# A change to a kernel

A Trainium2 kernel in raw Bass for eight cores. Each change is traced through the code before it is run; then its result is given, and at the end why.

## The inputs

From the reference program:

~~~python
kernel_name = 'mk_xattn_ffn_d2_seqx_r8_8f30dc'
~~~

The reference program's inputs, by name, type and shape, before any split over the cores:

~~~text
x: float32 [8, 128, 512]
ctx_4096: float32 [8, 128, 512]
mask_Bx1x4096_ff1: float32 [8, 1, 512]
mask_1x1xSxS2_ff0: float32 [1, 1, 128, 128]
L0_xattn_Wq: float32 [64, 128]
L0_xattn_bq: float32 [64]
L0_xattn_Wk: float32 [64, 128]
L0_xattn_bk: float32 [64]
L0_xattn_Wv: float32 [64, 128]
L0_xattn_bv: float32 [64]
L0_xattn_Wo: float32 [128, 64]
L0_xattn_bo: float32 [128]
L0_ffn_w_gate: float32 [1376, 512]
L0_ffn_w_up: float32 [1376, 512]
L0_ffn_w_down: float32 [512, 1376]
L1_xattn_Wq: float32 [4096, 512]
L1_xattn_Wk: float32 [1024, 512]
L1_xattn_Wv: float32 [1024, 512]
L1_xattn_Wo: float32 [512, 4096]
L1_xattn_q_norm_w: float32 [128]
L1_xattn_k_norm_w: float32 [128]
L1_ffn_w12: float32 [1024, 512]
L1_ffn_b12: float32 [1024]
L1_ffn_w3: float32 [512, 512]
L1_ffn_b3: float32 [512]
~~~

## The kernel

This version passes the check below. Parts that the changes do not touch are left out, as marked.

~~~python
from contextlib import ExitStack
import concourse.bass as bass
from concourse import mybir
F32 = mybir.dt.float32
FR = mybir.dt.float32r
ACT = mybir.ActivationFunctionType
ALU = mybir.AluOpType
AX_X = mybir.AxisListType.X
CORES = 8
P = 128
D = 512
KC = D // P
EPS = 1e-5
H0, DH0 = 8, 8
E0 = H0 * DH0
STACK = 32
NPATCH = D // P
MASKED = -1e30
KVH, GROUP, HD = 8, 4, 128
INTER = 1376
NBLK = -(-INTER // D)
LASTW = INTER - (NBLK - 1) * D
STREAM = (["k0", "k1", "v0", "g0", "u0", "g1", "u1", "d0", "g2", "u2", "d1", "d2", "v1", "q0", "q1"]
          + [n for g in range(2, KVH) for n in ([f"q{g}"] + [f"o{g - 3}"] * (g > 2))]
          + [f"o{g}" for g in range(KVH - 3, KVH)] + ["G", "U", "D"])
AT = {name: i for i, name in enumerate(STREAM)}
WHOLE = ("k0", "k1", "v0", "v1")
WIDTH = {"g2": LASTW, "u2": LASTW}
PARTS = {"d2": -(-LASTW // P)}
STAGES, SPLITS = 10, 4
SPLIT = [n for n in STREAM if n not in WHOLE]
SPLIT_AT = {name: i for i, name in enumerate(SPLIT)}
def units():
    out = []
    for name in SPLIT:
        n = PARTS.get(name, KC)
        out += [(name, 0, 2), (name, 2, n)]
    return out
UNITS = units()
def done_count(name, part=None):
    return max([i + 1 for i, (n, a, b) in enumerate(UNITS)
                if n == name and (part is None or a <= part < b)], default=0)
def used(name):
    return AT[name] + 1
def turned_parts(n):
    return n + 1 + (n >= NBLK - 1)
DOWN = ["d0", "d1", "d2"]
GATE = ["g0", "g1", "g2"]
UP = ["u0", "u1", "u2"]
HALF = D // 2
BIAS_STEPS = (3, 4, 5)
STEPS = KVH + 3
AHEAD = (1, 1, 1, 2, 2, 2, 2, 1, 2, 2, 0)
def share(n, i, of):
    return n * (i + 1) // of - n * i // of
def wait(eng, sem, value):
    if value > 0:
        eng.wait_ge(sem, value)
def build(nc, A, out):
    with ExitStack() as ctx:
        def alloc(stack):
            return lambda name, shape, dt=F32: stack.enter_context(nc.sbuf_tensor(name, shape, dt))
        ps = ctx.enter_context(nc.psum_tensor("ps", [P, 8, 512], F32))
        g_ = alloc(ctx)
        with nc.sbuf_tensor("stage", [P, STAGES, KC, D], F32) as stage:
            pass
        w_lo = g_("w_lo", [P, STAGES, KC, D], FR)
        w_hi = g_("w_hi", [P, SPLITS, KC, D], FR)
        x = g_("x", [P, D])
        xn = g_("xn", [P, D])
        hT_hi = g_("hT_hi", [P, KC, P], FR)
        hT_lo = g_("hT_lo", [P, KC, P], FR)
        ctxT = g_("ctxT", [P, KC, P])
        ident = g_("ident", [P, P])
        neghalf = g_("neghalf", [P, KVH])
# ... lines 76 to 122 left out
        with ExitStack() as l1:
# ... lines 124 to 127 left out
            bias_lo = a_("bias_lo", [1, 3 * D], FR)
            silu = a_("silu", [P, 2, D])
            gated = a_("gated", [P, 2, D])
            gT_hi = a_("gT_hi", [P, 2, KC, P], FR)
            gT_lo = a_("gT_lo", [P, 2, KC, P], FR)
            q_sq = a_("q_sq", [P, GROUP, HD])
            q_norm = a_("q_norm", [P, 2, GROUP, HD])
            qT = a_("qT", [P, 2, GROUP, P])
# ... lines 136 to 140 left out
            den = a_("den", [P, 2, GROUP])
            rden = a_("rden", [P, 2, GROUP])
            pT = a_("pT", [P, 2, GROUP, P])
            oT_hi = a_("oT_hi", [P, 2, GROUP, P], FR)
            oT_lo = a_("oT_lo", [P, 2, GROUP, P], FR)
        names = """x_in early_in ctxT_in ctx_in mask_in late_in att_in out_written
            ident_zero ident_ready const_ready
            hi_ready lo_ready chunk_used
            ln_step ln_rstd xn_ready ln_turned hT_hi_ready hT_lo_ready
            col_ready wst_hi_ready wst_lo_ready factor_ready maskb_ready xh_ready xl_ready
            stack_done neghi_ready stack_ready v0_done v0_ready vaug_ready
            s0_done max0_ready sub0_ready exp0_ready t0_done t0_ready t0_last_ready pv0_done rden0_ready o0_ready
            oT0_done gelu_ready gelhi_ready gello_ready wo0_hi_ready wo0_lo_ready wo0_done delta0_ready x_ready
            k_copied v_copied ksq_ready ksum_ready kvar_ready krstd_ready knorm_ready kT_done kT_copied
            half_done silu_ready gated_ready g_turned gT_hi_ready gT_lo_ready
            sq_ready qsum_ready qvar_ready rq_ready qnorm_ready q_turned qT_ready
            s_done masked_ready negmax_ready exp_ready rden_ready pn_ready p_turned pT_ready
            pv_done oT_hi_ready oT_lo_ready
            bias_hi_ready bias_lo_ready""".split()
        S = {n: ctx.enter_context(nc.semaphore(n)) for n in names}
        w_in = [ctx.enter_context(nc.semaphore(f"w_in{i}")) for i in range(STAGES)]
        STACKS = ((1, 6), (0, 7), (2, 5), (3, 4))
        T0_BANK = 4
        KV_BANK, PV0_BANK, WO0_BANK, OT0_BANK = 6, 7, 4, 5
        LN_BANK, GT_BANK, DOWN_BANK = 5, 6, 7
        KT_BANKS = 4, 5
        G1T_BANKS = 6, 4
        QT_BANK, S_BANK, PT_BANK, OT_BANK, WO_BANK = 2, 3, 4, 5, 6
        scores0 = ps[:, 0:4, :].rearrange("p a (s n) -> p a s n", s=4)
        pv0 = ps[:, PV0_BANK, 0:4 * H0 * (DH0 + 1)].rearrange("p (a h e) -> p a h e", a=NPATCH, h=H0)
        def heads(bank, n=GROUP):
            return ps[:, bank].rearrange("p (h d) -> p h d", h=n)
        def slot_of(name):
            return AT[name] % STAGES
        def chunk_in(eng, name):
            eng.wait_ge(w_in[slot_of(name)], 16 * (AT[name] // STAGES + 1))
        def low_maker(eng, V):
            todo = iter(UNITS)
            def lo(n):
                for _ in range(n):
                    name, a, b = next(todo)
                    eng.wait_ge(S["hi_ready"], done_count(name, b - 1))
                    at, s, w = slot_of(name), SPLIT_AT[name] % SPLITS, WIDTH.get(name, D)
                    V.tensor_tensor(w_lo[:, at, a:b, :w], stage[:, at, a:b, :w], w_hi[:, s, a:b, :w].bitcast(F32),
                                    ALU.subtract).then_inc(S["lo_ready"], 1)
            return lo
        block = ctx.enter_context(nc.Block())
        @block.sync
        def _(sp):
            sp.dma_start(x[:], A["x"]).then_inc(S["x_in"], 16)
            for dst, src in ((wst_in[:], A["wst"]), (stack_col[:, 0:6], A["stack_col"]),
                             (mask_sel_in[:], A["mask_sel"]), (mask_row[:], A["mask"])):
                sp.dma_start(dst, src).then_inc(S["early_in"], 16)
            sp.dma_start(ctxT[:], A["ctxT"]).then_inc(S["ctxT_in"], 16)
            def chunk_load(c):
                name = STREAM[c]
                if c >= STAGES:
                    sp.wait_ge(S["chunk_used"], c - STAGES + 1)
                n, w = PARTS.get(name, KC), WIDTH.get(name, D)
                sp.dma_start(stage[:, slot_of(name), 0:n, :w], A["weights"][c, :, 0:n, :w])\
                  .then_inc(w_in[slot_of(name)], 16)
            chunk_load(0)
            sp.dma_start(ctx_nat[:], A["ctx"]).then_inc(S["ctx_in"], 16)
            for dst, src in ((wv0[:], A["wv0"]), (bv0[:], A["bv0"].partition_broadcast(P)), (wo0_in[:], A["wo0"]),
                             (bo0[:], A["bo0"]), (norm_w[:, 0:2], A["norm_w"]),
                             (mask_b[:], A["mask"].rearrange("a s -> (a s)").partition_broadcast(P))):
                sp.dma_start(dst, src).then_inc(S["late_in"], 16)
            for c in range(1, STAGES):
                chunk_load(c)
            for c in range(STAGES, len(STREAM)):
                if STREAM[c] == "q0":
                    sp.wait_ge(S["x_ready"], 1)
                    sp.dma_start(mask1[:], A["mask1"]).then_inc(S["att_in"], 16)
                    sp.dma_start(bias_in[:], A["bias"]).then_inc(S["att_in"], 16)
                chunk_load(c)
            sp.wait_ge(S["x_ready"], 4)
            sp.dma_start(out, x[:]).then_inc(S["out_written"], 16)
            sp.wait_ge(S["out_written"], 16)
        @block.gpsimd
        def _(pool):
            V = nc.gpsimd
            V.memset(neghalf[:], -0.5).then_inc(S["const_ready"], 1)
            V.memset(ident[:], 0.0).then_inc(S["ident_zero"], 1)
            V.memset(ones[:], 1.0).then_inc(S["const_ready"], 1)
            V.memset(v_aug[:], 1.0).then_inc(S["vaug_ready"], 1)
            pool.wait_ge(S["ident_zero"], 1)
            V.affine_select(out=ident[:], in_=ident[:], compare_op=ALU.not_equal, fill=1.0, base=0,
                            pattern=[[-1, P]], channel_multiplier=1).then_inc(S["ident_ready"], 1)
            def ln_power(i):
                pool.wait_ge(S["ln_step"], 3 * i + 3)
                V.tensor_tensor(rstd[:], vareps[:], neghalf[:, 0:1], ALU.pow).then_inc(S["ln_rstd"], 1)
            pool.wait_ge(S["const_ready"], 2)
            ln_power(0)
            pool.wait_ge(S["wo0_hi_ready"], 1)
            V.tensor_tensor(wo0_lo[:], wo0_in[:], wo0_hi[:].bitcast(F32), ALU.subtract).then_inc(S["wo0_lo_ready"], 1)
            ln_power(1)
            pool.wait_ge(S["k_copied"], 2)
            V.tensor_tensor(k_norm[:], k_raw[:], k_raw[:], ALU.mult).then_inc(S["ksq_ready"], 1)
            pool.wait_ge(S["kvar_ready"], 1)
            V.tensor_tensor(krstd[:], kvar[:], neghalf[:], ALU.pow).then_inc(S["krstd_ready"], 1)
            pool.wait_ge(S["krstd_ready"], 1)
            V.tensor_tensor(k_norm[:], k_raw[:], krstd[:].unsqueeze(2).broadcast_to([P, KVH, HD]), ALU.mult)\
             .then_inc(S["knorm_ready"], 1)
            ln_power(2)
            for s in range(STEPS):
                if s < KVH:
                    pool.wait_ge(S["qvar_ready"], s + 1)
                    V.tensor_tensor(rq[:], qvar[:], neghalf[:, 0:GROUP], ALU.pow).then_inc(S["rq_ready"], 1)
                if 1 <= s <= KVH:
                    g = s - 1
                    pool.wait_ge(S["rden_ready"], g + 1)
                    V.tensor_tensor(prob[:, g % 2], prob[:, g % 2],
                                    rden[:, g % 2].unsqueeze(2).broadcast_to([P, GROUP, P]), ALU.mult)\
                     .then_inc(S["pn_ready"], 1)
                if s in BIAS_STEPS:
                    i = BIAS_STEPS.index(s)
                    cols = slice(i * D, (i + 1) * D)
                    pool.wait_ge(S["bias_hi_ready"], i + 1)
                    V.tensor_tensor(bias_lo[:, cols], bias_in[:, cols], bias_hi[:, cols].bitcast(F32), ALU.subtract)\
                     .then_inc(S["bias_lo_ready"], 1)
            ln_power(3)
        @block.scalar
        def _(act):
            def copy(o, i):
                return nc.scalar.activation(o, i, ACT.Copy)
            todo = iter(UNITS)
            def hi(n):
                for _ in range(n):
                    name, a, b = next(todo)
                    chunk_in(act, name)
                    if SPLIT_AT[name] >= SPLITS:
                        act.wait_ge(S["chunk_used"], AT[SPLIT[SPLIT_AT[name] - SPLITS]] + 1)
                    s, w = SPLIT_AT[name] % SPLITS, WIDTH.get(name, D)
                    copy(w_hi[:, s, a:b, :w], stage[:, slot_of(name), a:b, :w]).then_inc(S["hi_ready"], 1)
            act.wait_ge(S["early_in"], 16 * 4)
            copy(wst_hi[:], wst_in[:]).then_inc(S["wst_hi_ready"], 1)
            copy(mask_sel[:], mask_sel_in[:]).then_inc(S["wst_hi_ready"], 1)
            act.wait_ge(S["xn_ready"], 1)
            copy(xn0_hi[:], xn[:]).then_inc(S["xh_ready"], 1)
            act.wait_ge(S["col_ready"], 1)
# ... lines 281 to 284 left out
            def kv_copy(i):
                act.wait_ge(S["chunk_used"], used(WHOLE[i]))
                dst = (k_raw, v)[i // 2][:, 4 * (i % 2):4 * (i % 2) + 4]
                copy(dst, heads(KV_BANK)).then_inc(S[("k_copied", "v_copied")[i // 2]], 1)
            def exp0(u):
                q, half = divmod(u, 2)
                act.wait_ge(S["sub0_ready"], u + 1)
                w = work0[:, q, 2 * half:2 * half + 2]
                nc.scalar.activation(w, w, ACT.Exp, scale=float(DH0) ** -0.5).then_inc(S["exp0_ready"], 1)
            def evac_t0(u):
                q, half = divmod(u, 2)
                for j in range(2):
                    act.wait_ge(S["t0_done"], 2 * u + j + 1)
                    wait(act, S["pv0_done"], 4 * (q - 1) + 2 * half + j + 1)
                    copy(pT0[:, 2 * half + j], heads(T0_BANK + j)).then_inc(S["t0_ready"], 1)
            act.wait_ge(S["late_in"], 16 * 6)
            copy(wo0_hi[:], wo0_in[:]).then_inc(S["wo0_hi_ready"], 1)
            exp0(0)
            hi(1)
            evac_t0(0)
            exp0(1)
            hi(1)
            exp0(2)
            evac_t0(1)
            kv_copy(0)
            hi(1)
            exp0(3)
            evac_t0(2)
            hi(3)
            act.wait_ge(S["oT0_done"], 1)
            nc.scalar.activation(gel[:], ps[:, OT0_BANK, 0:2 * P].rearrange("p (s n) -> p s n", s=2), ACT.Gelu)\
              .then_inc(S["gelu_ready"], 1)
            act.wait_ge(S["gelu_ready"], 1)
            copy(gel_hi[:], gel[:]).then_inc(S["gelhi_ready"], 1)
            kv_copy(1)
            hi(2)
            def ln_high(i):
                act.wait_ge(S["ln_turned"], i)
                copy(hT_hi[:], heads(LN_BANK)).then_inc(S["hT_hi_ready"], 1)
            def gate(n, bank, w=D):
                act.wait_ge(S["chunk_used"], used(GATE[n]))
                wait(act, S["gated_ready"], n - 1)
                nc.scalar.activation(silu[:, n % 2, :w], ps[:, bank, :w], ACT.Silu).then_inc(S["silu_ready"], 1)
            def gated_high(n, parts=KC, rows=P):
                act.wait_ge(S["g_turned"], n + 1)
                if n >= 2:
                    act.wait_ge(S["chunk_used"], used(DOWN[n - 2]))
                m = parts if rows == P else parts - 1
                last = copy(gT_hi[:, n % 2, 0:m], heads(GT_BANK)[:, 0:m])
                if rows < P:
                    last.then_inc(S["gT_hi_ready"], 1)
                    last = copy(gT_hi[:rows, n % 2, m], heads(GT_BANK)[:rows, m])
                last.then_inc(S["gT_hi_ready"], 1)
            ln_high(1)
            kv_copy(2)
            gate(0, 0)
            hi(2)
            gated_high(0)
            gate(1, 2)
            hi(6)
            gate(2, 0, LASTW)
            gated_high(1)
            hi(2)
            gated_high(2, PARTS["d2"], LASTW % P)
            for n in range(2):
                act.wait_ge(S["kT_done"], n + 1)
                nc.scalar.activation(kT[:, 4 * n:4 * n + 4], heads(KT_BANKS[n]), ACT.Copy, scale=norm_w[:, 2:3])\
                  .then_inc(S["kT_copied"], 1)
            hi(4)
            ln_high(2)
            kv_copy(3)
            hi(2)
            for s in range(STEPS):
                n = 2 * AHEAD[s]
                if 1 <= s <= KVH:
                    g = s - 1
                    act.wait_ge(S["q_turned"], g + 1)
                    wait(act, S["s_done"], g - 1)
                    copy(qT[:, g % 2], heads(QT_BANK)).then_inc(S["qT_ready"], 1)
                if s <= KVH:
                    hi(share(n, 0, 4))
                if s < KVH:
                    act.wait_ge(S["chunk_used"], used(f"q{s}"))
                    wait(act, S["qsum_ready"], s)
                    nc.scalar.activation(q_sq[:], heads(s % 2), ACT.Square).then_inc(S["sq_ready"], 1)
                if s <= KVH:
                    hi(share(n, 1, 4))
                if s in BIAS_STEPS:
                    i = BIAS_STEPS.index(s)
                    cols = slice(i * D, (i + 1) * D)
                    act.wait_ge(S["att_in"], 32)
                    copy(bias_hi[:, cols], bias_in[:, cols]).then_inc(S["bias_hi_ready"], 1)
                    if s == BIAS_STEPS[-1]:
# ... lines 378 to 384 left out
                if 2 <= s <= KVH + 1:
                    g = s - 2
                    act.wait_ge(S["pv_done"], g + 1)
                    if g >= 2:
                        act.wait_ge(S["chunk_used"], used(f"o{g - 2}"))
                    copy(oT_hi[:, g % 2], heads(OT_BANK)).then_inc(S["oT_hi_ready"], 1)
                hi(share(n, 2, 4) + share(n, 3, 4) if s <= KVH else n)
            ln_high(3)
            for j in range(2):
                act.wait_ge(*((S["half_done"], 1) if j == 0 else (S["chunk_used"], used("G"))))
                nc.scalar.activation(silu[:, j, :HALF], ps[:, j, :HALF], ACT.Silu).then_inc(S["silu_ready"], 1)
                act.wait_ge(S["g_turned"], NBLK + j + 1)
                copy(gT_hi[:, 0, 2 * j:2 * j + 2], heads(G1T_BANKS[j])[:, 0:2]).then_inc(S["gT_hi_ready"], 1)
        @block.vector
        def _(dve):
            V = nc.vector
            lo = low_maker(dve, V)
            def layer_norm(i, between=lambda: None):
                wait(dve, S["x_ready"], i)
                V.bn_stats(stats[:], x[:]).then_inc(S["ln_step"], 1)
                dve.wait_ge(S["ln_step"], 3 * i + 1)
                V.bn_aggr(meanvar[:], stats[:]).then_inc(S["ln_step"], 1)
                dve.wait_ge(S["ln_step"], 3 * i + 2)
                V.tensor_scalar(vareps[:], meanvar[:, 1:2], EPS, None, ALU.add).then_inc(S["ln_step"], 1)
                between()
                dve.wait_ge(S["ln_rstd"], i + 1)
                V.tensor_scalar(xn[:], x[:], meanvar[:, 0:1], rstd[:], ALU.subtract, ALU.mult).then_inc(S["xn_ready"], 1)
            def ln_low(i):
                dve.wait_ge(S["hT_hi_ready"], i)
                V.tensor_tensor(hT_lo[:], heads(LN_BANK), hT_hi[:].bitcast(F32), ALU.subtract)\
                 .then_inc(S["hT_lo_ready"], 1)
            dve.wait_ge(S["x_in"], 16)
            def early():
                dve.wait_ge(S["early_in"], 16 * 4)
# ... lines 419 to 435 left out
            def soft0(u):
                q, half = divmod(u, 2)
                s = ps[:, 2 * half:2 * half + 2].rearrange("p a (s n) -> p (a s) n", n=P)
                dve.wait_ge(S["s0_done"], u + 1)
                V.tensor_reduce(smax0[:, u], s, AX_X, ALU.max).then_inc(S["max0_ready"], 1)
                dve.wait_ge(S["max0_ready"], u + 1)
                V.tensor_tensor(work0[:, q, 2 * half:2 * half + 2].rearrange("p a s n -> p (a s) n"), s,
                                smax0[:, u].unsqueeze(2).broadcast_to([P, 8, P]), ALU.subtract)\
                 .then_inc(S["sub0_ready"], 1)
            def evac_t0(u):
                q, half = divmod(u, 2)
                for j in range(2):
                    dve.wait_ge(S["t0_done"], 2 * u + j + 1)
                    wait(dve, S["pv0_done"], 4 * (q - 1) + 2 * half + j + 1)
                    V.tensor_copy(pT0[:, 2 * half + j], heads(T0_BANK + j)).then_inc(S["t0_last_ready"], 1)
            def out0():
                dve.wait_ge(S["pv0_done"], 8)
                V.reciprocal(rden0[:].unsqueeze(3), pv0[:, :, :, DH0:DH0 + 1]).then_inc(S["rden0_ready"], 1)
                dve.wait_ge(S["rden0_ready"], 1)
                V.tensor_tensor(o_tile[:].rearrange("p s (h e) -> p s h e", e=DH0), pv0[:, :, :, 0:DH0],
                                rden0[:].unsqueeze(3).broadcast_to([P, NPATCH, H0, DH0]), ALU.mult)\
                 .then_inc(S["o0_ready"], 1)
# ... lines 458 to 465 left out
            soft0(1)
            soft0(2)
            soft0(3)
            lo(4)
            evac_t0(3)
            out0()
            V.tensor_scalar(norm_w[:, 2:3], norm_w[:, 0:1], norm_w[:, 1:2], float(HD) ** -0.5,
                            ALU.mult, ALU.mult).then_inc(S["factor_ready"], 1)
            lo(2)
            dve.wait_ge(S["gelhi_ready"], 1)
            V.tensor_tensor(gel_lo[:], gel[:], gel_hi[:].bitcast(F32), ALU.subtract).then_inc(S["gello_ready"], 1)
            dve.wait_ge(S["wo0_done"], 1)
            V.scalar_tensor_tensor(mask_b[:], ps[:, WO0_BANK], bo0[:], mask_b[:], ALU.add, ALU.mult)\
# ... lines 479 to 481 left out
            def gate_up(n, bank, w=D):
                dve.wait_ge(S["silu_ready"], n + 1)
                dve.wait_ge(S["chunk_used"], used(UP[n]))
                wait(dve, S["g_turned"], n - 1)
                V.tensor_tensor(gated[:, n % 2, :w], ps[:, bank, :w], silu[:, n % 2, :w], ALU.mult)\
                 .then_inc(S["gated_ready"], 1)
            def gated_low(n, parts=KC, rows=P):
                dve.wait_ge(S["gT_hi_ready"], turned_parts(n))
                m = parts if rows == P else parts - 1
                last = V.tensor_tensor(gT_lo[:, n % 2, 0:m], heads(GT_BANK)[:, 0:m],
                                       gT_hi[:, n % 2, 0:m].bitcast(F32), ALU.subtract)
                if rows < P:
                    last.then_inc(S["gT_lo_ready"], 1)
                    last = V.tensor_tensor(gT_lo[:rows, n % 2, m], heads(GT_BANK)[:rows, m],
                                           gT_hi[:rows, n % 2, m].bitcast(F32), ALU.subtract)
                last.then_inc(S["gT_lo_ready"], 1)
            def add_to_x(bank, last):
                dve.wait_ge(S["chunk_used"], used(last))
                V.tensor_tensor(x[:], x[:], ps[:, bank], ALU.add).then_inc(S["x_ready"], 1)
            layer_norm(1)
            lo(2)
            ln_low(1)
            gate_up(0, 1)
            lo(2)
            gated_low(0)
            dve.wait_ge(S["ksq_ready"], 1)
            V.tensor_reduce(ksum[:], k_norm[:], AX_X, ALU.add).then_inc(S["ksum_ready"], 1)
            dve.wait_ge(S["ksum_ready"], 1)
            V.tensor_scalar(kvar[:], ksum[:], 1.0 / HD, EPS, ALU.mult, ALU.add).then_inc(S["kvar_ready"], 1)
            gate_up(1, 3)
            lo(4)
            gated_low(1)
            lo(2)
            gate_up(2, 1, LASTW)
            gated_low(2, PARTS["d2"], LASTW % P)
            lo(4)
            add_to_x(DOWN_BANK, "d2")
            layer_norm(2)
            ln_low(2)
            lo(4)
            dve.wait_ge(S["att_in"], 32)
            for s in range(STEPS):
                n = 2 * AHEAD[s]
                if 2 <= s <= KVH + 1:
                    g = s - 2
                    dve.wait_ge(S["p_turned"], g + 1)
                    wait(dve, S["pv_done"], g - 1)
                    V.tensor_copy(pT[:, g % 2], heads(PT_BANK)).then_inc(S["pT_ready"], 1)
                if s < KVH:
                    lo(share(n, 0, 4))
                    dve.wait_ge(S["sq_ready"], s + 1)
                    V.tensor_reduce(qsum[:], q_sq[:], AX_X, ALU.add).then_inc(S["qsum_ready"], 1)
                    dve.wait_ge(S["qsum_ready"], s + 1)
                    wait(dve, S["rq_ready"], s)
                    V.tensor_scalar(qvar[:], qsum[:], 1.0 / HD, EPS, ALU.mult, ALU.add).then_inc(S["qvar_ready"], 1)
                if 1 <= s <= KVH:
# ... lines 538 to 545 left out
                if s < KVH:
                    dve.wait_ge(S["rq_ready"], s + 1)
                    wait(dve, S["q_turned"], s - 1)
                    V.tensor_tensor(q_norm[:, s % 2], heads(s % 2), rq[:].unsqueeze(2).broadcast_to([P, GROUP, HD]),
                                    ALU.mult).then_inc(S["qnorm_ready"], 1)
                if s <= KVH:
                    lo(share(n, 1, 4) + (share(n, 0, 4) if s == KVH else 0))
                if 1 <= s <= KVH:
                    dve.wait_ge(S["exp_ready"], g + 1)
                    V.reciprocal(rden[:, g % 2], den[:, g % 2]).then_inc(S["rden_ready"], 1)
                if 2 <= s <= KVH + 1:
                    g = s - 2
                    dve.wait_ge(S["oT_hi_ready"], g + 1)
                    if g >= 2:
                        dve.wait_ge(S["chunk_used"], used(f"o{g - 2}"))
                    V.tensor_tensor(oT_lo[:, g % 2], heads(OT_BANK), oT_hi[:, g % 2].bitcast(F32), ALU.subtract)\
                     .then_inc(S["oT_lo_ready"], 1)
                lo(share(n, 2, 4) + share(n, 3, 4) if s <= KVH else n)
            add_to_x(WO_BANK, f"o{KVH - 1}")
            layer_norm(3)
            ln_low(3)
            for j in range(2):
                dve.wait_ge(S["silu_ready"], NBLK + j + 1)
                dve.wait_ge(*((S["half_done"], 2) if j == 0 else (S["chunk_used"], used("U"))))
                V.tensor_tensor(gated[:, j, :HALF], ps[:, 2 + j, :HALF], silu[:, j, :HALF], ALU.mult)\
                 .then_inc(S["gated_ready"], 1)
                dve.wait_ge(S["gT_hi_ready"], turned_parts(NBLK - 1) + j + 1)
                V.tensor_tensor(gT_lo[:, 0, 2 * j:2 * j + 2], heads(G1T_BANKS[j])[:, 0:2],
                                gT_hi[:, 0, 2 * j:2 * j + 2].bitcast(F32), ALU.subtract).then_inc(S["gT_lo_ready"], 1)
            add_to_x(DOWN_BANK, "D")
        @block.tensor
        def _(pe):
            T = nc.tensor
            def three(o, s_hi, s_lo, m_hi, m_lo, start, stop):
                T.matmul(o, s_hi, m_hi, start=start, stop=False)
                T.matmul(o, s_hi, m_lo, start=False, stop=False)
                return T.matmul(o, s_lo, m_hi, start=False, stop=stop)
            def part(name, p, o, s_hi, s_lo, start, stop, cols=None):
                pe.wait_ge(S["hi_ready"], done_count(name, p))
                pe.wait_ge(S["lo_ready"], done_count(name, p))
                at, s, w, rows = slot_of(name), SPLIT_AT[name] % SPLITS, WIDTH.get(name, D), s_hi.shape[0]
                cols = cols or slice(0, w)
                last = three(o, s_hi, s_lo, w_hi[:rows, s, p, cols], w_lo[:rows, at, p, cols], start, stop)
                if p == PARTS.get(name, KC) - 1 and cols.stop == w:
                    last.then_inc(S["chunk_used"], 1)
                return last
            def kv(name, p):
# ... lines 593 to 603 left out
            def turn(bank, src, n=KC, w=P):
                for k in range(n):
                    last = T.transpose(heads(bank)[:, k], src(k), ident[:])
                return last
# ... lines 608 to 691 left out
            def ln_turn(i):
                pe.wait_ge(S["xn_ready"], i + 1)
                turn(LN_BANK, lambda k: xn[:, k * P:(k + 1) * P]).then_inc(S["ln_turned"], 1)
            def ln_wait(i):
                pe.wait_ge(S["hT_lo_ready"], i)
            def project(name, bank, parts=range(KC), start=True):
                w = WIDTH.get(name, D)
                for k in parts:
                    part(name, k, ps[:, bank, :w], hT_hi[:, k], hT_lo[:, k], start and k == 0, k == KC - 1)
            def turn_gated(n, w=D):
                pe.wait_ge(S["gated_ready"], n + 1)
                if n:
                    pe.wait_ge(S["gT_lo_ready"], turned_parts(n - 1))
                for k in range(-(-w // P)):
                    cols = min(P, w - k * P)
                    last = T.transpose(heads(GT_BANK)[:cols, k], gated[:, n % 2, k * P:k * P + cols], ident[:])
                last.then_inc(S["g_turned"], 1)
            def down(n, start, stop, w=D):
                pe.wait_ge(S["gT_lo_ready"], turned_parts(n))
                parts = -(-w // P)
                for k in range(parts):
                    rows = min(P, w - k * P)
                    part(DOWN[n], k, ps[:, DOWN_BANK], gT_hi[:rows, n % 2, k], gT_lo[:rows, n % 2, k],
                         start and k == 0, stop and k == parts - 1)
            ln_turn(1)
            kv("v0", 3)
# ... lines 718 to 740 left out
            for s in range(STEPS):
                def output(parts):
                    for h in parts:
                        part(f"o{s - 3}", h, ps[:, WO_BANK], oT_hi[:, (s - 3) % 2, h], oT_lo[:, (s - 3) % 2, h],
                             s == 3 and h == 0, s == STEPS - 1 and h == GROUP - 1)
                if s < KVH:
                    project(f"q{s}", s % 2, range(KC if s == 1 else 2))
# ... lines 748 to 765 left out
                        T.matmul(o, ones_r[:], bias_hi[:, cols], start=True, stop=False)
                        T.matmul(o, ones_r[:], bias_lo[:, cols], start=False, stop=False)
                if s >= 3:
                    pe.wait_ge(S["oT_lo_ready"], s - 2)
                if s > KVH:
                    output(range(2))
                if 1 <= s <= KVH:
# ... lines 773 to 780 left out
                if 2 <= s <= KVH + 1:
                    g = s - 2
                    if g == 0:
                        pe.wait_ge(S["v_copied"], 2)
                    pe.wait_ge(S["pT_ready"], g + 1)
                    wait(pe, S["oT_lo_ready"], g)
                    T.matmul(ps[:, OT_BANK], v[:, g], pT[:, g % 2].rearrange("p h n -> p (h n)"), start=True, stop=True)\
                     .then_inc(S["pv_done"], 1)
                if s >= 3:
                    output(range(2, GROUP))
            ln_turn(3)
            ln_wait(3)
            def half_project(name, bank, j):
                for k in range(KC):
                    last = part(name, k, ps[:, bank, :HALF], hT_hi[:, k], hT_lo[:, k], False, k == KC - 1,
                                slice(j * HALF, (j + 1) * HALF))
                if j == 0:
                    last.then_inc(S["half_done"], 1)
            def half_turn(j):
                pe.wait_ge(S["gated_ready"], NBLK + j + 1)
                for k in range(2):
                    last = T.transpose(heads(G1T_BANKS[j])[:, k], gated[:, j, k * P:(k + 1) * P], ident[:])
                last.then_inc(S["g_turned"], 1)
            def half_down(j):
                pe.wait_ge(S["gT_lo_ready"], turned_parts(NBLK - 1) + j + 1)
                for k in range(2 * j, 2 * j + 2):
                    part("D", k, ps[:, DOWN_BANK], gT_hi[:, 0, k], gT_lo[:, 0, k], False, k == KC - 1)
            half_project("G", 0, 0)
            half_project("U", 2, 0)
            half_project("G", 1, 1)
# ... lines 811 to 815 left out
def kernel(**inputs):
# ... lines 817 to 844 left out
    def put(name, w, row, col):
        block = w.T[row:row + D, col:col + D]
        for k in range(-(-block.shape[0] // P)):
            b = block[k * P:(k + 1) * P]
            weights[AT[name], :b.shape[0], k, :b.shape[1]] = b
# ... lines 850 to 887 left out
    A = {n[3:]: nc.dram_tensor(n, v.shape, mybir.dt.from_np(v.dtype), kind="ExternalInput").ap()
         for n, v in feeds[0].items()}
    out = nc.dram_tensor("out_0", (P, D), F32, kind="ExternalOutput").ap()
# ... lines 891 to 894 left out
~~~

## The check

Each version is built for the chip and then run in the instruction-level simulator with its race detector on. The run must end, and the outputs must be finite and agree with the reference within bounds. A version can fail by a data race, a semaphore race, a deadlock, NaN or inf, wrong values, a read of memory that it has not written, or a refusal by the build. The simulator fills memory that was never written with NaN and refuses most reads of bytes that still belong to an earlier tile.

## Change 1, to the kernel above

~~~diff
--- before.py
+++ after.py
@@ -27,19 +27,7 @@
 WHOLE = ("k0", "k1", "v0", "v1")
 WIDTH = {"g2": LASTW, "u2": LASTW}
 PARTS = {"d2": -(-LASTW // P)}
-STAGES, SPLITS = 10, 4
-SPLIT = [n for n in STREAM if n not in WHOLE]
-SPLIT_AT = {name: i for i, name in enumerate(SPLIT)}
-def units():
-    out = []
-    for name in SPLIT:
-        n = PARTS.get(name, KC)
-        out += [(name, 0, 2), (name, 2, n)]
-    return out
-UNITS = units()
-def done_count(name, part=None):
-    return max([i + 1 for i, (n, a, b) in enumerate(UNITS)
-                if n == name and (part is None or a <= part < b)], default=0)
+STAGES = 14
 def used(name):
     return AT[name] + 1
 def turned_parts(n):
@@ -62,14 +50,10 @@
             return lambda name, shape, dt=F32: stack.enter_context(nc.sbuf_tensor(name, shape, dt))
         ps = ctx.enter_context(nc.psum_tensor("ps", [P, 8, 512], F32))
         g_ = alloc(ctx)
-        with nc.sbuf_tensor("stage", [P, STAGES, KC, D], F32) as stage:
-            pass
-        w_lo = g_("w_lo", [P, STAGES, KC, D], FR)
-        w_hi = g_("w_hi", [P, SPLITS, KC, D], FR)
+        stage = g_("stage", [P, STAGES, KC, D])
         x = g_("x", [P, D])
         xn = g_("xn", [P, D])
-        hT_hi = g_("hT_hi", [P, KC, P], FR)
-        hT_lo = g_("hT_lo", [P, KC, P], FR)
+        hT = g_("hT", [P, KC, P])
         ctxT = g_("ctxT", [P, KC, P])
         ident = g_("ident", [P, P])
         neghalf = g_("neghalf", [P, KVH])
@@ -128,8 +112,7 @@
             bias_lo = a_("bias_lo", [1, 3 * D], FR)
             silu = a_("silu", [P, 2, D])
             gated = a_("gated", [P, 2, D])
-            gT_hi = a_("gT_hi", [P, 2, KC, P], FR)
-            gT_lo = a_("gT_lo", [P, 2, KC, P], FR)
+            gT = a_("gT", [P, 2, KC, P])
             q_sq = a_("q_sq", [P, GROUP, HD])
             q_norm = a_("q_norm", [P, 2, GROUP, HD])
             qT = a_("qT", [P, 2, GROUP, P])
@@ -141,21 +124,20 @@
             den = a_("den", [P, 2, GROUP])
             rden = a_("rden", [P, 2, GROUP])
             pT = a_("pT", [P, 2, GROUP, P])
-            oT_hi = a_("oT_hi", [P, 2, GROUP, P], FR)
-            oT_lo = a_("oT_lo", [P, 2, GROUP, P], FR)
+            oT = a_("oT", [P, 2, GROUP, P])
         names = """x_in early_in ctxT_in ctx_in mask_in late_in att_in out_written
             ident_zero ident_ready const_ready
-            hi_ready lo_ready chunk_used
-            ln_step ln_rstd xn_ready ln_turned hT_hi_ready hT_lo_ready
+            chunk_used
+            ln_step ln_rstd xn_ready ln_turned hT_ready
             col_ready wst_hi_ready wst_lo_ready factor_ready maskb_ready xh_ready xl_ready
             stack_done neghi_ready stack_ready v0_done v0_ready vaug_ready
             s0_done max0_ready sub0_ready exp0_ready t0_done t0_ready t0_last_ready pv0_done rden0_ready o0_ready
             oT0_done gelu_ready gelhi_ready gello_ready wo0_hi_ready wo0_lo_ready wo0_done delta0_ready x_ready
             k_copied v_copied ksq_ready ksum_ready kvar_ready krstd_ready knorm_ready kT_done kT_copied
-            half_done silu_ready gated_ready g_turned gT_hi_ready gT_lo_ready
+            half_done silu_ready gated_ready g_turned gT_ready
             sq_ready qsum_ready qvar_ready rq_ready qnorm_ready q_turned qT_ready
             s_done masked_ready negmax_ready exp_ready rden_ready pn_ready p_turned pT_ready
-            pv_done oT_hi_ready oT_lo_ready
+            pv_done oT_ready
             bias_hi_ready bias_lo_ready""".split()
         S = {n: ctx.enter_context(nc.semaphore(n)) for n in names}
         w_in = [ctx.enter_context(nc.semaphore(f"w_in{i}")) for i in range(STAGES)]
@@ -174,16 +156,6 @@
             return AT[name] % STAGES
         def chunk_in(eng, name):
             eng.wait_ge(w_in[slot_of(name)], 16 * (AT[name] // STAGES + 1))
-        def low_maker(eng, V):
-            todo = iter(UNITS)
-            def lo(n):
-                for _ in range(n):
-                    name, a, b = next(todo)
-                    eng.wait_ge(S["hi_ready"], done_count(name, b - 1))
-                    at, s, w = slot_of(name), SPLIT_AT[name] % SPLITS, WIDTH.get(name, D)
-                    V.tensor_tensor(w_lo[:, at, a:b, :w], stage[:, at, a:b, :w], w_hi[:, s, a:b, :w].bitcast(F32),
-                                    ALU.subtract).then_inc(S["lo_ready"], 1)
-            return lo
         block = ctx.enter_context(nc.Block())
         @block.sync
         def _(sp):
@@ -263,15 +235,6 @@
         def _(act):
             def copy(o, i):
                 return nc.scalar.activation(o, i, ACT.Copy)
-            todo = iter(UNITS)
-            def hi(n):
-                for _ in range(n):
-                    name, a, b = next(todo)
-                    chunk_in(act, name)
-                    if SPLIT_AT[name] >= SPLITS:
-                        act.wait_ge(S["chunk_used"], AT[SPLIT[SPLIT_AT[name] - SPLITS]] + 1)
-                    s, w = SPLIT_AT[name] % SPLITS, WIDTH.get(name, D)
-                    copy(w_hi[:, s, a:b, :w], stage[:, slot_of(name), a:b, :w]).then_inc(S["hi_ready"], 1)
             act.wait_ge(S["early_in"], 16 * 4)
             copy(wst_hi[:], wst_in[:]).then_inc(S["wst_hi_ready"], 1)
             copy(mask_sel[:], mask_sel_in[:]).then_inc(S["wst_hi_ready"], 1)
@@ -300,75 +263,60 @@
             act.wait_ge(S["late_in"], 16 * 6)
             copy(wo0_hi[:], wo0_in[:]).then_inc(S["wo0_hi_ready"], 1)
             exp0(0)
-            hi(1)
             evac_t0(0)
             exp0(1)
-            hi(1)
             exp0(2)
             evac_t0(1)
             kv_copy(0)
-            hi(1)
             exp0(3)
             evac_t0(2)
-            hi(3)
             act.wait_ge(S["oT0_done"], 1)
             nc.scalar.activation(gel[:], ps[:, OT0_BANK, 0:2 * P].rearrange("p (s n) -> p s n", s=2), ACT.Gelu)\
               .then_inc(S["gelu_ready"], 1)
             act.wait_ge(S["gelu_ready"], 1)
             copy(gel_hi[:], gel[:]).then_inc(S["gelhi_ready"], 1)
             kv_copy(1)
-            hi(2)
-            def ln_high(i):
+            def ln_evac(i):
                 act.wait_ge(S["ln_turned"], i)
-                copy(hT_hi[:], heads(LN_BANK)).then_inc(S["hT_hi_ready"], 1)
+                copy(hT[:], heads(LN_BANK)).then_inc(S["hT_ready"], 1)
             def gate(n, bank, w=D):
                 act.wait_ge(S["chunk_used"], used(GATE[n]))
                 wait(act, S["gated_ready"], n - 1)
                 nc.scalar.activation(silu[:, n % 2, :w], ps[:, bank, :w], ACT.Silu).then_inc(S["silu_ready"], 1)
-            def gated_high(n, parts=KC, rows=P):
+            def gated_evac(n, parts=KC, rows=P):
                 act.wait_ge(S["g_turned"], n + 1)
                 if n >= 2:
                     act.wait_ge(S["chunk_used"], used(DOWN[n - 2]))
                 m = parts if rows == P else parts - 1
-                last = copy(gT_hi[:, n % 2, 0:m], heads(GT_BANK)[:, 0:m])
+                last = copy(gT[:, n % 2, 0:m], heads(GT_BANK)[:, 0:m])
                 if rows < P:
-                    last.then_inc(S["gT_hi_ready"], 1)
-                    last = copy(gT_hi[:rows, n % 2, m], heads(GT_BANK)[:rows, m])
-                last.then_inc(S["gT_hi_ready"], 1)
-            ln_high(1)
+                    last.then_inc(S["gT_ready"], 1)
+                    last = copy(gT[:rows, n % 2, m], heads(GT_BANK)[:rows, m])
+                last.then_inc(S["gT_ready"], 1)
+            ln_evac(1)
             kv_copy(2)
             gate(0, 0)
-            hi(2)
-            gated_high(0)
+            gated_evac(0)
             gate(1, 2)
-            hi(6)
             gate(2, 0, LASTW)
-            gated_high(1)
-            hi(2)
-            gated_high(2, PARTS["d2"], LASTW % P)
+            gated_evac(1)
+            gated_evac(2, PARTS["d2"], LASTW % P)
             for n in range(2):
                 act.wait_ge(S["kT_done"], n + 1)
                 nc.scalar.activation(kT[:, 4 * n:4 * n + 4], heads(KT_BANKS[n]), ACT.Copy, scale=norm_w[:, 2:3])\
                   .then_inc(S["kT_copied"], 1)
-            hi(4)
-            ln_high(2)
+            ln_evac(2)
             kv_copy(3)
-            hi(2)
             for s in range(STEPS):
-                n = 2 * AHEAD[s]
                 if 1 <= s <= KVH:
                     g = s - 1
                     act.wait_ge(S["q_turned"], g + 1)
                     wait(act, S["s_done"], g - 1)
                     copy(qT[:, g % 2], heads(QT_BANK)).then_inc(S["qT_ready"], 1)
-                if s <= KVH:
-                    hi(share(n, 0, 4))
                 if s < KVH:
                     act.wait_ge(S["chunk_used"], used(f"q{s}"))
                     wait(act, S["qsum_ready"], s)
                     nc.scalar.activation(q_sq[:], heads(s % 2), ACT.Square).then_inc(S["sq_ready"], 1)
-                if s <= KVH:
-                    hi(share(n, 1, 4))
                 if s in BIAS_STEPS:
                     i = BIAS_STEPS.index(s)
                     cols = slice(i * D, (i + 1) * D)
@@ -387,18 +335,16 @@
                     act.wait_ge(S["pv_done"], g + 1)
                     if g >= 2:
                         act.wait_ge(S["chunk_used"], used(f"o{g - 2}"))
-                    copy(oT_hi[:, g % 2], heads(OT_BANK)).then_inc(S["oT_hi_ready"], 1)
-                hi(share(n, 2, 4) + share(n, 3, 4) if s <= KVH else n)
-            ln_high(3)
+                    copy(oT[:, g % 2], heads(OT_BANK)).then_inc(S["oT_ready"], 1)
+            ln_evac(3)
             for j in range(2):
                 act.wait_ge(*((S["half_done"], 1) if j == 0 else (S["chunk_used"], used("G"))))
                 nc.scalar.activation(silu[:, j, :HALF], ps[:, j, :HALF], ACT.Silu).then_inc(S["silu_ready"], 1)
                 act.wait_ge(S["g_turned"], NBLK + j + 1)
-                copy(gT_hi[:, 0, 2 * j:2 * j + 2], heads(G1T_BANKS[j])[:, 0:2]).then_inc(S["gT_hi_ready"], 1)
+                copy(gT[:, 0, 2 * j:2 * j + 2], heads(G1T_BANKS[j])[:, 0:2]).then_inc(S["gT_ready"], 1)
         @block.vector
         def _(dve):
             V = nc.vector
-            lo = low_maker(dve, V)
             def layer_norm(i, between=lambda: None):
                 wait(dve, S["x_ready"], i)
                 V.bn_stats(stats[:], x[:]).then_inc(S["ln_step"], 1)
@@ -409,10 +355,6 @@
                 between()
                 dve.wait_ge(S["ln_rstd"], i + 1)
                 V.tensor_scalar(xn[:], x[:], meanvar[:, 0:1], rstd[:], ALU.subtract, ALU.mult).then_inc(S["xn_ready"], 1)
-            def ln_low(i):
-                dve.wait_ge(S["hT_hi_ready"], i)
-                V.tensor_tensor(hT_lo[:], heads(LN_BANK), hT_hi[:].bitcast(F32), ALU.subtract)\
-                 .then_inc(S["hT_lo_ready"], 1)
             dve.wait_ge(S["x_in"], 16)
             def early():
                 dve.wait_ge(S["early_in"], 16 * 4)
@@ -466,12 +408,10 @@
             soft0(1)
             soft0(2)
             soft0(3)
-            lo(4)
             evac_t0(3)
             out0()
             V.tensor_scalar(norm_w[:, 2:3], norm_w[:, 0:1], norm_w[:, 1:2], float(HD) ** -0.5,
                             ALU.mult, ALU.mult).then_inc(S["factor_ready"], 1)
-            lo(2)
             dve.wait_ge(S["gelhi_ready"], 1)
             V.tensor_tensor(gel_lo[:], gel[:], gel_hi[:].bitcast(F32), ALU.subtract).then_inc(S["gello_ready"], 1)
             dve.wait_ge(S["wo0_done"], 1)
@@ -485,50 +425,27 @@
                 wait(dve, S["g_turned"], n - 1)
                 V.tensor_tensor(gated[:, n % 2, :w], ps[:, bank, :w], silu[:, n % 2, :w], ALU.mult)\
                  .then_inc(S["gated_ready"], 1)
-            def gated_low(n, parts=KC, rows=P):
-                dve.wait_ge(S["gT_hi_ready"], turned_parts(n))
-                m = parts if rows == P else parts - 1
-                last = V.tensor_tensor(gT_lo[:, n % 2, 0:m], heads(GT_BANK)[:, 0:m],
-                                       gT_hi[:, n % 2, 0:m].bitcast(F32), ALU.subtract)
-                if rows < P:
-                    last.then_inc(S["gT_lo_ready"], 1)
-                    last = V.tensor_tensor(gT_lo[:rows, n % 2, m], heads(GT_BANK)[:rows, m],
-                                           gT_hi[:rows, n % 2, m].bitcast(F32), ALU.subtract)
-                last.then_inc(S["gT_lo_ready"], 1)
             def add_to_x(bank, last):
                 dve.wait_ge(S["chunk_used"], used(last))
                 V.tensor_tensor(x[:], x[:], ps[:, bank], ALU.add).then_inc(S["x_ready"], 1)
             layer_norm(1)
-            lo(2)
-            ln_low(1)
             gate_up(0, 1)
-            lo(2)
-            gated_low(0)
             dve.wait_ge(S["ksq_ready"], 1)
             V.tensor_reduce(ksum[:], k_norm[:], AX_X, ALU.add).then_inc(S["ksum_ready"], 1)
             dve.wait_ge(S["ksum_ready"], 1)
             V.tensor_scalar(kvar[:], ksum[:], 1.0 / HD, EPS, ALU.mult, ALU.add).then_inc(S["kvar_ready"], 1)
             gate_up(1, 3)
-            lo(4)
-            gated_low(1)
-            lo(2)
             gate_up(2, 1, LASTW)
-            gated_low(2, PARTS["d2"], LASTW % P)
-            lo(4)
             add_to_x(DOWN_BANK, "d2")
             layer_norm(2)
-            ln_low(2)
-            lo(4)
             dve.wait_ge(S["att_in"], 32)
             for s in range(STEPS):
-                n = 2 * AHEAD[s]
                 if 2 <= s <= KVH + 1:
                     g = s - 2
                     dve.wait_ge(S["p_turned"], g + 1)
                     wait(dve, S["pv_done"], g - 1)
                     V.tensor_copy(pT[:, g % 2], heads(PT_BANK)).then_inc(S["pT_ready"], 1)
                 if s < KVH:
-                    lo(share(n, 0, 4))
                     dve.wait_ge(S["sq_ready"], s + 1)
                     V.tensor_reduce(qsum[:], q_sq[:], AX_X, ALU.add).then_inc(S["qsum_ready"], 1)
                     dve.wait_ge(S["qsum_ready"], s + 1)
@@ -548,30 +465,16 @@
                     wait(dve, S["q_turned"], s - 1)
                     V.tensor_tensor(q_norm[:, s % 2], heads(s % 2), rq[:].unsqueeze(2).broadcast_to([P, GROUP, HD]),
                                     ALU.mult).then_inc(S["qnorm_ready"], 1)
-                if s <= KVH:
-                    lo(share(n, 1, 4) + (share(n, 0, 4) if s == KVH else 0))
                 if 1 <= s <= KVH:
                     dve.wait_ge(S["exp_ready"], g + 1)
                     V.reciprocal(rden[:, g % 2], den[:, g % 2]).then_inc(S["rden_ready"], 1)
-                if 2 <= s <= KVH + 1:
-                    g = s - 2
-                    dve.wait_ge(S["oT_hi_ready"], g + 1)
-                    if g >= 2:
-                        dve.wait_ge(S["chunk_used"], used(f"o{g - 2}"))
-                    V.tensor_tensor(oT_lo[:, g % 2], heads(OT_BANK), oT_hi[:, g % 2].bitcast(F32), ALU.subtract)\
-                     .then_inc(S["oT_lo_ready"], 1)
-                lo(share(n, 2, 4) + share(n, 3, 4) if s <= KVH else n)
             add_to_x(WO_BANK, f"o{KVH - 1}")
             layer_norm(3)
-            ln_low(3)
             for j in range(2):
                 dve.wait_ge(S["silu_ready"], NBLK + j + 1)
                 dve.wait_ge(*((S["half_done"], 2) if j == 0 else (S["chunk_used"], used("U"))))
                 V.tensor_tensor(gated[:, j, :HALF], ps[:, 2 + j, :HALF], silu[:, j, :HALF], ALU.mult)\
                  .then_inc(S["gated_ready"], 1)
-                dve.wait_ge(S["gT_hi_ready"], turned_parts(NBLK - 1) + j + 1)
-                V.tensor_tensor(gT_lo[:, 0, 2 * j:2 * j + 2], heads(G1T_BANKS[j])[:, 0:2],
-                                gT_hi[:, 0, 2 * j:2 * j + 2].bitcast(F32), ALU.subtract).then_inc(S["gT_lo_ready"], 1)
             add_to_x(DOWN_BANK, "D")
         @block.tensor
         def _(pe):
@@ -580,12 +483,11 @@
                 T.matmul(o, s_hi, m_hi, start=start, stop=False)
                 T.matmul(o, s_hi, m_lo, start=False, stop=False)
                 return T.matmul(o, s_lo, m_hi, start=False, stop=stop)
-            def part(name, p, o, s_hi, s_lo, start, stop, cols=None):
-                pe.wait_ge(S["hi_ready"], done_count(name, p))
-                pe.wait_ge(S["lo_ready"], done_count(name, p))
-                at, s, w, rows = slot_of(name), SPLIT_AT[name] % SPLITS, WIDTH.get(name, D), s_hi.shape[0]
+            def part(name, p, o, src, start, stop, cols=None):
+                chunk_in(pe, name)
+                w, rows = WIDTH.get(name, D), src.shape[0]
                 cols = cols or slice(0, w)
-                last = three(o, s_hi, s_lo, w_hi[:rows, s, p, cols], w_lo[:rows, at, p, cols], start, stop)
+                last = T.matmul(o, src, stage[:rows, slot_of(name), p, cols], start=start, stop=stop)
                 if p == PARTS.get(name, KC) - 1 and cols.stop == w:
                     last.then_inc(S["chunk_used"], 1)
                 return last
@@ -693,25 +595,25 @@
                 pe.wait_ge(S["xn_ready"], i + 1)
                 turn(LN_BANK, lambda k: xn[:, k * P:(k + 1) * P]).then_inc(S["ln_turned"], 1)
             def ln_wait(i):
-                pe.wait_ge(S["hT_lo_ready"], i)
+                pe.wait_ge(S["hT_ready"], i)
             def project(name, bank, parts=range(KC), start=True):
                 w = WIDTH.get(name, D)
                 for k in parts:
-                    part(name, k, ps[:, bank, :w], hT_hi[:, k], hT_lo[:, k], start and k == 0, k == KC - 1)
+                    part(name, k, ps[:, bank, :w], hT[:, k], start and k == 0, k == KC - 1)
             def turn_gated(n, w=D):
                 pe.wait_ge(S["gated_ready"], n + 1)
                 if n:
-                    pe.wait_ge(S["gT_lo_ready"], turned_parts(n - 1))
+                    pe.wait_ge(S["gT_ready"], turned_parts(n - 1))
                 for k in range(-(-w // P)):
                     cols = min(P, w - k * P)
                     last = T.transpose(heads(GT_BANK)[:cols, k], gated[:, n % 2, k * P:k * P + cols], ident[:])
                 last.then_inc(S["g_turned"], 1)
             def down(n, start, stop, w=D):
-                pe.wait_ge(S["gT_lo_ready"], turned_parts(n))
+                pe.wait_ge(S["gT_ready"], turned_parts(n))
                 parts = -(-w // P)
                 for k in range(parts):
                     rows = min(P, w - k * P)
-                    part(DOWN[n], k, ps[:, DOWN_BANK], gT_hi[:rows, n % 2, k], gT_lo[:rows, n % 2, k],
+                    part(DOWN[n], k, ps[:, DOWN_BANK], gT[:rows, n % 2, k],
                          start and k == 0, stop and k == parts - 1)
             ln_turn(1)
             kv("v0", 3)
@@ -741,7 +643,7 @@
             for s in range(STEPS):
                 def output(parts):
                     for h in parts:
-                        part(f"o{s - 3}", h, ps[:, WO_BANK], oT_hi[:, (s - 3) % 2, h], oT_lo[:, (s - 3) % 2, h],
+                        part(f"o{s - 3}", h, ps[:, WO_BANK], oT[:, (s - 3) % 2, h],
                              s == 3 and h == 0, s == STEPS - 1 and h == GROUP - 1)
                 if s < KVH:
                     project(f"q{s}", s % 2, range(KC if s == 1 else 2))
@@ -766,7 +668,7 @@
                         T.matmul(o, ones_r[:], bias_hi[:, cols], start=True, stop=False)
                         T.matmul(o, ones_r[:], bias_lo[:, cols], start=False, stop=False)
                 if s >= 3:
-                    pe.wait_ge(S["oT_lo_ready"], s - 2)
+                    pe.wait_ge(S["oT_ready"], s - 2)
                 if s > KVH:
                     output(range(2))
                 if 1 <= s <= KVH:
@@ -783,7 +685,7 @@
                     if g == 0:
                         pe.wait_ge(S["v_copied"], 2)
                     pe.wait_ge(S["pT_ready"], g + 1)
-                    wait(pe, S["oT_lo_ready"], g)
+                    wait(pe, S["oT_ready"], g)
                     T.matmul(ps[:, OT_BANK], v[:, g], pT[:, g % 2].rearrange("p h n -> p (h n)"), start=True, stop=True)\
                      .then_inc(S["pv_done"], 1)
                 if s >= 3:
@@ -792,7 +694,7 @@
             ln_wait(3)
             def half_project(name, bank, j):
                 for k in range(KC):
-                    last = part(name, k, ps[:, bank, :HALF], hT_hi[:, k], hT_lo[:, k], False, k == KC - 1,
+                    last = part(name, k, ps[:, bank, :HALF], hT[:, k], False, k == KC - 1,
                                 slice(j * HALF, (j + 1) * HALF))
                 if j == 0:
                     last.then_inc(S["half_done"], 1)
@@ -802,9 +704,9 @@
                     last = T.transpose(heads(G1T_BANKS[j])[:, k], gated[:, j, k * P:(k + 1) * P], ident[:])
                 last.then_inc(S["g_turned"], 1)
             def half_down(j):
-                pe.wait_ge(S["gT_lo_ready"], turned_parts(NBLK - 1) + j + 1)
+                pe.wait_ge(S["gT_ready"], turned_parts(NBLK - 1) + j + 1)
                 for k in range(2 * j, 2 * j + 2):
-                    part("D", k, ps[:, DOWN_BANK], gT_hi[:, 0, k], gT_lo[:, 0, k], False, k == KC - 1)
+                    part("D", k, ps[:, DOWN_BANK], gT[:, 0, k], False, k == KC - 1)
             half_project("G", 0, 0)
             half_project("U", 2, 0)
             half_project("G", 1, 1)
~~~

### Trace

1. Hunks in order.
 - Constants: `SPLIT`, `UNITS`, `done_count` go; `STAGES, SPLITS = 10, 4` becomes `STAGES = 14`.
 - Allocation: `w_lo`, `w_hi` and the released `stage` become one live fp32 `stage`; `hT`, `gT`, `oT` replace hi/lo pairs.
 - Semaphores: `hi_ready`, `lo_ready` and the hi/lo pairs for hT, gT, oT go; `hT_ready`, `gT_ready`, `oT_ready` come; `w_in` grows to 14.
 - Scalar: all `hi(...)` go; `ln_evac`, `gated_evac` and the oT copy write the new buffers from banks 5, 6, 5.
 - Vector: all `lo(...)`, `ln_low`, `gated_low` and the oT_lo subtraction go.
 - Tensor: `part` waits with `chunk_in` and issues one fp32 matmul from `stage`; its callers take `hT`, `gT`, `oT`.
 - The sync block has no hunk, but reads `STAGES` in three places.

2. Space. The old `stage` was opened and closed with `pass`, so `w_lo` lay on its bytes: 10·4·512·4 = 81920, plus `w_hi` at 4·8192 = 32768, giving 114688 bytes per partition. The new `stage` is 14·8192 = 114688. Dropping one of each pair saves 2048 (hT), 4096 (gT) and 4096 (oT). No growth.

3. Operands. Is `T.matmul(o, src, stage[:rows, slot_of(name), p, cols], ...)` legal? Stationary and moving operands are both F32 in SBUF, and the output is at most 512 fp32 columns, one bank. For d2's last part, LASTW = 1376 − 1024 = 352, parts = 3, rows = 96: `gT[:96, 0, 2]` against `stage[:96, ...]`, partitions starting at 0 on both sides. `gated_evac(2, 3, 96)` writes exactly those 96 rows. Shapes agree.

4. Counts. `gT_ready`: n=0 gives 1, n=1 gives 2, n=2 gives two increments, total 4, and `turned_parts(2)` = 2+1+1 = 4. The tail adds 5 and 6, and `half_down` waits for 4+j+1. `hT_ready` is 1, 2, 3 for `ln_wait(1..3)`. `oT_ready` reaches g+1 after `pv_done` g+1, and output at s waits s−2, the count for g = s−3. All meet.

5. Slot reuse. `slot_of` is AT % 14. For c ≥ 14, `sp.wait_ge(S["chunk_used"], c - STAGES + 1)`: c=14 (q1, slot 0) waits for 1, when k0 is used; a middle one, c=20, waits for 7, when u1 is used. `chunk_in` asks w_in[0] ≥ 32 for q1 and ≥ 16 for k0. The second load in a slot starts only after the tensor engine consumed the first, so two DMAs never share an unfinished count there.

6. What else hangs on `STAGES` in the sync block? The stream indices are k0 0, k1 1, v0 2, g0 3, u0 4, g1 5, u1 6, d0 7, g2 8, u2 9, d1 10, d2 11, v1 12, q0 13, q1 14. The first loop is `for c in range(1, STAGES): chunk_load(c)`, formerly c = 1..9 and now c = 1..13, so q0 is loaded by it. The second is `for c in range(STAGES, len(STREAM))`, formerly starting at d1 (10), now at q1 (14). Inside it stands `if STREAM[c] == "q0":`, which guards `sp.wait_ge(S["x_ready"], 1)`, the DMA into `mask1` and the DMA into `bias_in`, each incrementing `att_in` by 16. With c starting at 14 the name q0 never comes up: c = 14 is q1, and all later names are q2 and up, o0 and up, G, U, D. The branch is dead.

7. Does anything else raise `att_in`? The sync block's early list increments `early_in` four times and its late list `late_in` six times; the only `att_in` increments are the two in the dead branch. No printed DMA on another queue does it, and the partly omitted regions of other engines are unchanged from code in which the sync branch supplied exactly the 32. So `att_in` stays 0.

8. Who waits? Vector, after `layer_norm(2)`: `dve.wait_ge(S["att_in"], 32)`. Scalar at s = 3, 4, 5: `act.wait_ge(S["att_in"], 32)`. The vector wait is unconditional and ahead of the attention loop. After it vector never writes `qsum`, so `qsum_ready` stays 0; scalar does `q_sq` for s = 0 and stops at s = 1 at the latest in `wait(act, S["qsum_ready"], 1)`. Pool stops at `qvar_ready` ≥ 1. `x_ready` has reached 2 (the first adapter, then d2); sync cannot pass `sp.wait_ge(S["x_ready"], 4)`. Nothing frees the chain.

9. Can something fail before that point? Removed waits: `lo(...)` tied vector to scalar through `hi_ready`. Before `add_to_x(DOWN_BANK, "d2")` vector had done 4+2+2+2+4+2+4 = 20 low units, while scalar had done 1+1+1+3+2+2+6+2 = 18 high units before the two kT copies. Units 19 and 20 came after those copies. So the old low units ordered vector's `add_to_x`, and through `xn_ready` the tensor engine's `ln_turn(2)` into bank 5, behind scalar's read of bank 5 (`KT_BANKS[1]`).

10. Is that order now lost? The new chain down d2 → `chunk_used` → `add_to_x` → `layer_norm(2)` → `ln_turn(2)` needs only `gated_evac(2)`, which precedes the kT copies on scalar. A wait on `kT_copied` by the tensor engine would restore the order; the lines around there (718 to 740) are left out. A bank-5 conflict is therefore possible but not established. In time, the copies face bn_stats, bn_aggr, a pool power and a normalisation before the turn.

11. Other bank reuses. Bank 6 from v0 to the gated turn: `turn_gated(0)` waits `gated_ready` 1, which follows `silu_ready` 1, issued by scalar after `kv_copy(2)` and waiting on its result chain; scalar is strict FIFO. `turn_gated(1)` waits `gT_ready` 1, so evacuation ends first. hT overwritten by `ln_evac(2)`: `ln_turned` 2 is raised by a tensor instruction after u2's matmuls, and matmuls complete in program order, per the Trainium skill's TensorE page. `gated_evac(2)` waits for d0's use before overwriting gT slot 0. These close.

12. Forecast. The missing `mask1` and `bias` loads leave `att_in` at 0 on every schedule, so vector blocks for ever before the attention loop. That is certain; the bank-5 conflict of step 10 depends on unprinted lines. Reads of the never-loaded `mask1` and `bias_in` lie behind those waits and are not reached. A hang is expected first.

Verdict before the run: it deadlocks (chance of passing: 3 in 100).

### Result

The version deadlocked.

~~~text
DeadlockException: Deadlock detected!
simulate(): machine quiescent with 50 timeline(s) still parked — deadlock:
  core 0 I-110: parked on SemWait { wait: SyncWait { sync_type: semaphore, id: 111, ant_name: Some("chunk_used"), wait_mode: sem_ge_imm, wait_value: Some(16), wait_reg: None }, receive_overhead_ns: 0 }
  core 0 I-144: parked on SemWait { wait: SyncWait { sync_type: semaphore, id: 165, ant_name: Some("qvar_ready"), wait_mode: sem_ge_imm, wait_value: Some(1), wait_reg: None }, receive_overhead_ns: 35 }
  core 0 I-261: parked on SemWait { wait: SyncWait { sync_type: semaphore, id: 168, ant_name: Some("q_turned"), wait_mode: sem_ge_imm, wait_value: Some(1), wait_reg: None }, receive_overhead_ns: 8 }
[cut]
~~~

## Trying a fix

Steps 6 to 8 found it. `chunk_used` 16 is sync loading G (29 − 14 + 1), `qvar_ready` 1 is Pool, `q_turned` 1 is scalar. The two loads must run again; `c == STAGES + 3` keeps them behind `chunk_used` 3. A wait for step 10's bank 5 order is added too.

~~~diff
--- before.py
+++ after.py
@@ -181,5 +181,5 @@
                 chunk_load(c)
             for c in range(STAGES, len(STREAM)):
-                if STREAM[c] == "q0":
+                if c == STAGES + 3:
                     sp.wait_ge(S["x_ready"], 1)
                     sp.dma_start(mask1[:], A["mask1"]).then_inc(S["att_in"], 16)
@@ -594,4 +594,6 @@
             def ln_turn(i):
                 pe.wait_ge(S["xn_ready"], i + 1)
+                if i == 2:
+                    pe.wait_ge(S["kT_copied"], 2)
                 turn(LN_BANK, lambda k: xn[:, k * P:(k + 1) * P]).then_inc(S["ln_turned"], 1)
             def ln_wait(i):
~~~

The branch now runs at c = 17, so `att_in` reaches 32; `x_ready` 1 and `chunk_used` 3 come before attention and need neither load. The wait for `kT_copied` 2 closes bank 5: scalar makes both copies before `ln_evac(2)`, so no cycle forms. No space is added. The remaining risk is another order that the removed `hi_ready` and `lo_ready` waits gave to left-out lines. A pass is likelier than not. Chance of passing: 76 in 100.

The patched version passed the check.

The run confirms that with both loads issued the chain ends; the patched version was not run on a chip. The first hunk cures the fault. It issues the loads after those of q1 to q3. The `kT_copied` wait was not tested alone. It guesses at lines 718 to 740 and may repeat a wait there. Its "so no cycle forms" also needs `kT_done` 2 raised before `ln_turn(2)`, in left-out lines too.

## Why change 1 failed

The rule comes from the code: a DMA keyed to one element of `STREAM` is issued only if the loop that holds it visits that element. At 10 stages index 13 lay in the second loop, which protected the original. A chip would hang as well (not run): the Trainium skill's page on debugging hangs lists an unsatisfiable semaphore wait as a cause.

The trace in hindsight. The forecast was right. Step 6 decided it, by finding the dead branch; steps 7 and 8 followed it to vector's wait.

One count is false, without effect on the verdict: step 1 says that the sync block reads `STAGES` in three places, but the printed code reads it in four, `if c >= STAGES:`, `c - STAGES + 1` and the two loop ranges. Step 11's "waiting on its result chain" has no support in the printed code: `gate(0, 0)` waits for `chunk_used` alone, and only scalar's own order puts it after `kv_copy(2)`. Recounted, these hold: 114688 bytes in step 2, `turned_parts(2)` = 4, and 20 low against 18 high units in step 9. Step 8's bounds hold but are loose: scalar stopped earlier at s = 1, on `q_turned` 1, and sync on `chunk_used` 16, before `x_ready` 4.

Steps 7 and 10 touch left-out lines and say so. The failing version stopped before the end, but scalar, parked on `q_turned` 1, was already past both kT copies and `ln_evac(2)`, so the bank-5 accesses of step 10 had run with no race reported; the patched version carries the added `kT_copied` wait.

To carry over. When a ring depth such as `STAGES` changes, check every loop whose bounds use it for a side action keyed to a particular element, and confirm that this element still falls in the loop that holds the action.
